# A change to a kernel

A Trainium2 kernel in raw Bass. Each change is traced through the code before it is run; then its result is given, and at the end why.

## The inputs

From the reference program:

~~~python
kernel_name = 'mk_cond_resid_d2_seqx_r8_2ae67f'
~~~

The reference program's inputs, by name, type and shape:

~~~text
x: float32 [32, 32, 128]
cond_1024: float32 [32, 128]
L0_cond_w_q: float32 [128, 128]
L0_cond_b_q: float32 [128]
L0_cond_w_k: float32 [128, 128]
L0_cond_b_k: float32 [128]
L0_cond_w_v: float32 [128, 128]
L0_cond_b_v: float32 [128]
L0_cond_w_o: float32 [128, 128]
L0_cond_b_o: float32 [128]
L0_cond_w_f1: float32 [128, 512]
L0_cond_b_f1: float32 [512]
L0_cond_w_f2: float32 [512, 128]
L0_cond_b_f2: float32 [128]
L0_cond_w_ada: float32 [128, 768]
L0_cond_b_ada: float32 [768]
L1_cond_gate_w: float32 [384, 4]
L1_cond_gate_b: float32 [4]
L1_cond_time_w: float32 [128, 8]
L1_cond_time_b: float32 [8]
L1_cond_ew1: float32 [4, 128, 512]
L1_cond_eb1: float32 [4, 512]
L1_cond_ew2: float32 [4, 512, 128]
L1_cond_eb2: float32 [4, 128]
L1_cond_sw1: float32 [128, 512]
L1_cond_sb1: float32 [512]
L1_cond_sw2: float32 [512, 128]
L1_cond_sb2: float32 [128]
~~~

## The kernel

This version passes the check below. Parts that the changes do not touch are left out, as marked.

~~~python
import math
import concourse.bass as bass
from concourse import mybir
from contextlib import ExitStack
B, S, D = 32, 32, 128
H, HD, FF = 16, 8, 512
E = 4
P = 128
TILES = B * S // P
BT = P // S
NG = 2
TG = TILES // NG
# ... lines 13 to 15 left out
NHG = H // HG
FC = FF // P
# ... lines 18 to 24 stand in the diff
R_QKV, R_BO, R_BF2, R_BG, R_GB, R_TB, R_B2 = 0, 384, 512, 640, 896, 900, 908
R_END = 908 + (E + 1) * D
def _beta(a, b):
    return math.exp(math.lgamma(a) + math.lgamma(b) - math.lgamma(a + b))
RATIO = _beta(HD / 2, 0.5) / _beta(D / 2, 0.5)
MAX_ARG = 0.9999899864196777
A = math.atanh(MAX_ARG)
TINY = 1e-30
EPS = 1e-7
def cond_resid_kernel(nc, x, consts, sels, cols, rows, w_ada, w_qkv, w_o, w_f1, w_f2, w_up, w_down, out):
# ... lines 35 to 41 left out
    with ctx:
        def sb(name, shape, dt=f32):
            return ctx.enter_context(nc.sbuf_tensor(name, shape, dt))
        def sem(name):
            return ctx.enter_context(nc.semaphore(name))
        cst = sb("cst", [P, C_END])
        sel = sb("sel", [GB, S_END])
        col = sb("col", [P, K_END])
# ... lines 50 to 54 left out
        wdn0 = sb("wdn0", [P, FC, D])
        whi = sb("whi", [P, E + 1, FF], f32r)
# ... lines 57 to 63 stand in the diff
        silu = sb("silu", [P, B])
        mod = sb("mod", [GB, NG, 2 * E])
        xin = sb("xin", [P, TILES, D])
        xres = sb("xres", [P, TILES, D])
        x1 = sb("x1", [P, TILES, D])
        xn = sb("xn", [P, TILES, D])
        x3 = xn
# ... lines 71 to 95 left out
        mv = sb("mv", [P, 2, TILES, 2])
        st = sb("st", [P, 2, 24, TILES])
        xsq = sb("xsq", [P, BT, NG])
        heads = sb("heads", [P, NG, 4, 204])
        onrm = sb("onrm", [P, 4, TILES])
# ... lines 101 to 104 left out
        gs = sb("gs", [GB, NG, 5])
        wtok = sb("wtok", [P, E, TILES])
# ... lines 107 to 113 stand in the diff
        hsq_ready hpair_ready hsum_ready hss_mm f_mm x3hi_ready x3lo_ready agg_ready mod_ready gate_mm
# ... lines 115 to 128 stand in the diff
        nc_v, nc_a, nc_t, nc_p = nc.vector, nc.scalar, nc.tensor, nc.gpsimd
        def T(g):
# ... lines 131 to 136 stand in the diff
        OB = [3, 2]
        UPB = [3, 0, 1, 2]
# ... lines 139 to 141 left out
        def oo(g, i):
            return heads[:, g].rearrange("p i w -> p (i w)")[:, i * TG * H:(i + 1) * TG * H]
# ... lines 144 to 146 left out
        def _(sp):
            for g in range(NG):
                sp.dma_start(xin[:, T(g), :], x[T(g)].rearrange("t p d -> p t d")).then_inc(x_in[g], 16)
            sp.dma_start(row[:], rows.broadcast_to([P, R_END])).then_inc(s["rows_in"], 16)
            sp.dma_start(wqkv[:], w_qkv).then_inc(s["wqkv_in"], 16)
            sp.dma_start(wo[:], w_o).then_inc(s["wmlp_in"], 16)
            sp.dma_start(wf1[:], w_f1).then_inc(s["wmlp_in"], 16)
            sp.dma_start(wf2[:], w_f2.rearrange("p (c d) -> p c d", c=FC)).then_inc(s["wmlp_in"], 16)
            def load_up(e):
                sp.dma_start(wraw[:, e, :], w_up[e]).then_inc(w_in[e], 16)
            def load_down(e):
                sp.dma_start(wdn[e], w_down[e].rearrange("p (c d) -> p c d", c=FC)).then_inc(w_in[e], 16)
            load_down(0)
            for g in range(NG):
# ... lines 161 to 168 stand in the diff
            sp.wait_ge(s["adag_ready"], 1)
            sp.dma_start(gain_dram, adag[:]).then_inc(s["gain_out"], 16)
            sp.wait_ge(s["gain_out"], 16)
            for b in range(BT):
                sp.dma_start(gain[b * S:(b + 1) * S, :, :],
                             gain_dram.rearrange("(t b) d -> b t d", b=BT)[b:b + 1].broadcast_to([S, TILES, 2 * D])) \
                    .then_inc(s["gain_in"], 16)
# ... lines 176 to 179 left out
            for g in range(NG):
                for i in range(2):
                    sp.wait_ge(s["moe_acc"][g], E + 2 + i)
                    sp.dma_start(out[half_tiles(g, i)].rearrange("t p d -> p t d"),
                                 x3[:, half_tiles(g, i), :]).then_inc(s["stored"], 16)
            sp.wait_ge(s["stored"], 16 * 2 * NG)
        @block.vector
        def _(v):
            steps = [0]
            def step(ins):
                ins.then_inc(s["vec_step"], 1)
                steps[0] += 1
            def settle():
                v.wait_ge(s["vec_step"], steps[0])
            def link(ins):
                step(ins)
                settle()
# ... lines 197 to 204 stand in the diff
                                       col[:, K_BADA + j:K_BADA + j + 1], float(j % 2), ALU.add,
                                       ALU.add).then_inc(s["adaT_ready"], 1)
            def adag_out():
                v.wait_ge(s["rows_in"], 16)
                v.wait_ge(s["ada_mm"], 2)
                nc_v.tensor_tensor(adag[:], bank[4][0:B, 0:2 * D], row[0:B, R_BG:R_BG + 2 * D],
# ... lines 211 to 258 stand in the diff
            def modulate(g, j):
                v.wait_ge(s["trans_mm"][g], nth(TRANS, f"xnT{j}"))
# ... lines 261 to 272 left out
                nc_v.tensor_tensor(y3, y3, sh, ALU.add).then_inc(s["yT_ready"][g], 1)
            def clamp_y(g, j):
                q = lambda i: st[:, j, i, T(g)]
# ... lines 276 to 283 stand in the diff
                for i, t in enumerate(tiles(g)):
                    v.wait_ge(s["qkv_mm"][g], i + 1)
                    nc_v.scalar_tensor_tensor(qkv[:, t, :], bk(g, (i + 2) % 4)[:, 0:3 * D], st[:, 0, 17, t:t + 1],
                                              row[:, R_QKV:R_QKV + 3 * D], ALU.mult, ALU.add).then_inc(s["qkv_ready"][g], 1)
            def head_sums(g):
                v.wait_ge(s["qsq_ready"][g], TG)
                h0 = heads[:, g, 0, :]
                link(nc_v.tensor_reduce(h0[:, 0:n_hd], qsq[:, g].rearrange("p (h d) -> p h d", d=HD), X, ALU.add))
                nc_v.tensor_reduce(h0[:, n_hd:n_hd + 3 * TG], h0[:, 0:n_hd].rearrange("p (w h) -> p w h", h=H),
                                   X, ALU.add).then_inc(s["vals"][g], 1)
# ... lines 294 to 300 stand in the diff
                nc_v.scalar_tensor_tensor(w3(hh(3)), w3(hh(2)), A,
                                          hh(3)[:, n_hd:n_hd + 3 * TG].unsqueeze(2).broadcast_to([P, 3 * TG, H]),
# ... lines 303 to 305 left out
                nc_v.tensor_tensor(qk[:, T(g), :].rearrange("p t (h d) -> p t h d", d=HD),
                                   qkv[:, T(g), 0:2 * D].rearrange("p t (h d) -> p t h d", d=HD),
                                   c4.unsqueeze(3).broadcast_to([P, TG, 2 * H, HD]), ALU.mult).then_inc(s["qk_ready"][g], 1)
            def clamp_v(g):
# ... lines 310 to 312 left out
                nc_v.tensor_tensor(vv, vv, c.unsqueeze(3).broadcast_to([P, TG, H, HD]), ALU.mult).then_inc(s["v_ready"][g], 1)
            def expand_q(g):
                v.wait_ge(s["trans_mm"][g], nth(TRANS, "qT"))
                hm = cst[:, C_HM:C_HM + HG].unsqueeze(1).broadcast_to([P, BT, HG]).unsqueeze(3).broadcast_to([P, BT, HG, S])
                for i in range(TG):
                    qq = bk(g, 0)[:, i * P:(i + 1) * P].rearrange("p (r s) -> p r s", s=S).unsqueeze(2) \
                        .broadcast_to([P, BT, HG, S])
                    nc_v.tensor_tensor(qexp[:, g, i * BT:(i + 1) * BT], qq, hm, ALU.mult).then_inc(s["qexp_ready"][g], 1)
# ... lines 321 to 333 stand in the diff
                                   o[:, T(g)].rearrange("p t h w -> p (t h) w")[:, :, 0:HD],
                                   oo(g, 3).unsqueeze(2).broadcast_to([P, n, HD]), ALU.mult).then_inc(s["ain_ready"][g], 1)
                link(nc_v.tensor_tensor(oo(g, 4), oo(g, 3), oo(g, 3), ALU.mult))
                link(nc_v.tensor_tensor(oo(g, 4), oo(g, 4), oo(g, 1), ALU.mult))
                nc_v.tensor_reduce(onrm[:, 0, T(g)], oo(g, 4).rearrange("p (t h) -> p t h", t=TG), X,
# ... lines 339 to 346 stand in the diff
                    nc_v.scalar_tensor_tensor(ap[:, t, :], bk(g, bnk)[:, (t % TG) * D:(t % TG + 1) * D],
                                              onrm[:, 2, t:t + 1], row[:, bias:bias + D],
                                              ALU.mult, ALU.add).then_inc(s["ap_ready"][g], 1)
                def gained(t, i):
                    v.wait_ge(s["ap_ready"][g], n0 + i + 1)
                    nc_v.tensor_tensor(gt[:, t, :], ap[:, t, :], gain[:, t, j * D:(j + 1) * D],
                                       ALU.mult).then_inc(s["gt_ready"][g], 1)
                def dot(t, i):
                    v.wait_ge(s["gt_ready"][g], n0 + i + 1)
# ... lines 356 to 358 left out
                v.wait_ge(s["gain_in"], 16 * BT)
# ... lines 360 to 369 left out
                if j == 0:
                    v.wait_ge(s["xsq_in"], 16 * TG * BT)
                link(nc_v.tensor_scalar(q(0), q(1) if j else xsq[:, :, g], float(D), None, ALU.mult))
                step(nc_v.tensor_scalar(q(3), q(0), -1.0, 1.0, ALU.mult, ALU.add))
# ... lines 374 to 397 stand in the diff
                nc_v.tensor_tensor(q(3), q(3), q(8), ALU.mult).then_inc(s["vals"][g], 1)
                link(nc_v.tensor_tensor(q(5), q(5), q(8), ALU.mult))
# ... lines 400 to 417 left out
            def hidden(g):
                v.wait_ge(s["rsb_ready"][g], 1)
                for i, c in enumerate(UPB):
                    v.wait_ge(s["up_mm"][g], i + 1)
                    nc_v.scalar_tensor_tensor(hf[:, g, i, :], rsb[:, g, :], col[:, K_BF1 + i:K_BF1 + i + 1], bk(g, c)[:, :],
                                              ALU.mult, ALU.add).then_inc(s["hf_ready"][g], 1)
            def sum_hidden(g):
                v.wait_ge(s["hsq_ready"][g], FC)
                step(nc_v.tensor_tensor(hsq[:, g, 2, :], hsq[:, g, 2, :], hsq[:, g, 3, :], ALU.add))
                v.wait_ge(s["hpair_ready"][g], 1)
                settle()
# ... lines 429 to 435 stand in the diff
                link(nc_v.tensor_tensor(mod[:, g, :], bk(g, 1)[0:GB, 8:8 + 2 * E], row[0:GB, R_TB:R_TB + 2 * E], ALU.add))
                nc_v.tensor_scalar(mod[:, g, 0:E], mod[:, g, 0:E], 1.0, None, ALU.add).then_inc(s["mod_ready"][g], 1)
            def x3_low(g):
                v.wait_ge(s["x3hi_ready"][g], 1)
                nc_v.tensor_tensor(x3lo[:, g, :], bk(g, 3)[:, :], x3hi[:, g, :].bitcast(f32),
                                   ALU.subtract).then_inc(s["x3lo_ready"][g], 1)
            def gate_inputs(g):
# ... lines 443 to 454 left out
            def gate_logits(g):
                L = lambda i: gl[:, g, i, :]
                v.wait_ge(s["gate_mm"][g], nth(GATES, "logit"))
# ... lines 458 to 461 left out
                nc_v.tensor_reduce(gs[:, g, 0:1], L(0), X, ALU.max, negate=True).then_inc(s["vals"][g], 1)
            def gate_weights(g):
# ... lines 464 to 483 left out
            def token_weights(g):
                v.wait_ge(s["gate_mm"][g], nth(GATES, "token"))
                nc_v.tensor_tensor(wtok[:, :, T(g)].rearrange("p e t -> p t e"),
                                   bk(g, 3)[:, 8:8 + E * TG].rearrange("p (t e) -> p t e", e=E),
                                   cst[:, C_WM:C_WM + E].unsqueeze(1).broadcast_to([P, TG, E]),
                                   ALU.mult).then_inc(s["wtok_ready"][g], 1)
            def accumulate(g, e):
# ... lines 491 to 511 left out
            def x_stats(g):
                v.wait_ge(x_in[g], 16)
                stats(g, 0, xin)
# ... lines 515 to 588 stand in the diff
            x3_low(1)
            gate_inputs(1)
# ... lines 591 to 601 left out
            accumulate(1, 4)
        @block.scalar
# ... lines 604 to 620 stand in the diff
            def square_y(g, j):
                a.wait_ge(s["yT_ready"][g], j + 1)
# ... lines 623 to 636 stand in the diff
            def exps(g):
                for k, i in enumerate(BANKS):
# ... lines 639 to 645 stand in the diff
                for b in range(BT):
                    rows32 = slice(b * S, (b + 1) * S)
                    act(vblk[rows32, T(g), :, b, 0:HD], qkv[rows32, T(g), 2 * D:3 * D].rearrange("p t (h d) -> p t h d", d=HD),
                        ACT.Copy).then_inc(s["vblk_ready"][g], 1)
            def copy_o(g):
# ... lines 651 to 656 left out
                act(osq[:, T(g), :].rearrange("p t (h d) -> p (t h) d", d=HD),
# ... lines 658 to 670 stand in the diff
                    t = g * TG + i
                    a.wait_ge(s[ready][g], n0 + i + 1)
                    act(qk[:, t, lane * D:(lane + 1) * D], src[:, t, :], ACT.Square,
                        accum_out=st[:, j, q, t:t + 1]).then_inc(s["sq_done"][g], 1)
                for i in range(TG + 1):
                    if i < TG:
                        square(i, ap, "ap_ready", 0, 20)
# ... lines 678 to 684 stand in the diff
            def branch_scaled(g, j):
                a.wait_ge(s["vals"][g], nth(VALS, f"beta{j}"))
                for t in tiles(g) if j == 0 else tiles(g)[1::2]:
                    act(tmp[:, t, :], gt[:, t, :], ACT.Copy, scale=st[:, j, 3, t:t + 1]).then_inc(s["xtmp_mid"][g], 1)
            def copy_rsb(g):
                a.wait_ge(s["rsb_mm"][g], 1)
                act(rsb[:, g, :], bk(g, 2)[:, :], ACT.Copy).then_inc(s["rsb_ready"][g], 1)
            def square_hidden(g):
                for c in range(FC):
                    a.wait_ge(s["hf_ready"][g], c + 1)
# ... lines 695 to 701 stand in the diff
            def gate_exp(g):
                a.wait_ge(s["vals"][g], nth(VALS, "logit"))
                act(gl[:, g, 1, :], gl[:, g, 0, :], ACT.Exp, bias=gs[:, g, 0:1]).then_inc(s["funcs"][g], 1)
            def gelu(g, e):
                if e >= 2:
                    a.wait_ge(s["moe_y"][g], e - 1)
                for c in range(FC):
                    a.wait_ge(s["moe_up"][g], e * FC + c + 1)
                    act(hT[e % 2][:, g, c, :], bk(g, (e * FC + c) % 3)[:, :], ACT.Gelu_apprx_tanh,
                        bias=col[:, K_EB1 + e * FC + c:K_EB1 + e * FC + c + 1]).then_inc(s["moe_h"][g], 1)
            a.dma_start(cst[:], consts).then_inc(s["consts_in"], 16)
            a.dma_start(col[:], cols).then_inc(s["consts_in"], 16)
# ... lines 714 to 776 stand in the diff
            tanh_norm(1, 1)
            gelu(0, 3)
# ... lines 779 to 785 left out
            gelu(1, 3)
            gelu(1, 4)
# ... lines 788 to 800 stand in the diff
                p.wait_ge(s["wtok_ready"][g], 1)
                b2 = lambda e: row[:, R_B2 + e * D:R_B2 + (e + 1) * D].unsqueeze(1).broadcast_to([P, TG, D])
                prod = yT[:, g, :].rearrange("p (t d) -> p t d", d=D)
                for e in range(E + 1):
# ... lines 805 to 808 left out
                    if e:
                        p.wait_ge(s["bias_ready"][g], min(2 * e, 2 * E - 1))
                        nc_p.tensor_tensor(bacc[:, T(g), :], bacc[:, T(g), :], prod if e < E else b2(E), ALU.add) \
# ... lines 812 to 825 stand in the diff
                nc_p.tensor_tensor(hsq[:, g, 0, :], hsq[:, g, 0, :], hsq[:, g, 1, :], ALU.add).then_inc(s["hpair_ready"][g], 1)
            def add_x(g):
                p.wait_ge(xres_in[g], 16 * TG)
                for i, t in enumerate(tiles(g)[1::2]):
# ... lines 830 to 850 stand in the diff
            def ada():
# ... lines 852 to 860 left out
            def transpose_group(dst, src, g):
                for i, t in enumerate(tiles(g)):
                    last = tr(dst[:, i * P:(i + 1) * P], src[:, t, :], ident)
                last.then_inc(s["trans_mm"][g], 1)
            def norm_rows(g, j):
                pe.wait_ge(s["ones_ready"], 1)
                pe.wait_ge(s["ysq_ready"][g], j + 1)
                if j == 1:
                    pe.wait_ge(s["silu_ready"], 1)
# ... lines 870 to 873 left out
                last.then_inc(s["yss_mm"][g], 1)
            def xn_transposed(g, j):
                pe.wait_ge(s["xn_even"][g], (j + 1) * TG // 2)
# ... lines 877 to 895 left out
            def transpose_qk(g):
                pe.wait_ge(s["qk_ready"][g], 1)
                for half in range(2):
                    transpose_group(bk(g, half), qk[:, :, half * D:(half + 1) * D], g)
            def scores(g):
# ... lines 901 to 912 left out
            def weigh_v(g):
# ... lines 914 to 924 left out
            def transpose_ain(g):
                pe.wait_ge(s["ain_ready"][g], 1)
                transpose_group(bk(g, 2), ain, g)
            def project_out(g):
                pe.wait_ge(s["wmlp_in"], 48)
                pe.wait_ge(s["ainT_ready"][g], 1)
                for t in range(TG):
                    last = mm(bk(g, 3)[:, t * D:(t + 1) * D], ainT[:, g, t * P:(t + 1) * P], wo[:], start=True, stop=True)
                last.then_inc(s["ap_mm"][g], 1)
# ... lines 934 to 951 left out
            def hidden_norms(g):
                pe.wait_ge(s["hsum_ready"][g], 1)
                for t in range(TG):
                    last = mm(bk(g, 1)[:, t:t + 1], hsq[:, g, 0, t * P:(t + 1) * P], ones[:], start=True, stop=True)
                last.then_inc(s["hss_mm"][g], 1)
# ... lines 957 to 963 left out
            def transpose_x3(g):
                pe.wait_ge(s["x3_ready"][g], TG)
                transpose_group(bk(g, 3), x3, g)
            def gate(g):
# ... lines 968 to 973 left out
            def token_weights(g):
# ... lines 975 to 980 left out
            def up(g, e):
# ... lines 982 to 1010 left out
            norm_rows(0, 0)
# ... lines 1012 to 1052 stand in the diff
            down(0, 1)
            up(0, 3)
# ... lines 1055 to 1065 stand in the diff
            up(1, 3)
            down(1, 2)
# ... lines 1068 to 1072 left out
def _constants(np):
# ... lines 1074 to 1078 left out
    keep[SEG:2 * SEG, 1] = 0
    keep[0:SEG, 2] = 0
# ... lines 1081 to 1086 stand in the diff
def kernel(**inputs):
    import numpy as np
# ... lines 1089 to 1124 left out
~~~

## The check

Each version is built for the chip and then run in the instruction-level simulator with its race detector on. The run must end, and the outputs must be finite and agree with the reference within bounds. A version can fail by a data race, a semaphore race, a deadlock, NaN or inf, wrong values, a read of memory that it has not written, or a refusal by the build. The simulator fills memory that was never written with NaN and refuses most reads of bytes that still belong to an earlier tile.

## Change 1, to the kernel above

~~~diff
--- before.py
+++ after.py
@@ -18,7 +18,7 @@
 VW = HD + 1
 SEG = 10
 TAIL = S - 2 * SEG
-C_ID, C_HM, C_WM, C_TRI, C_TINY, C_END = 0, 128, 132, 136, 152, 153
+C_ID, C_HM, C_WM, C_TRI, C_TINY, C_EPS, C_LNA, C_END = 0, 128, 132, 136, 152, 153, 154, 155
 S_SEL, S_END = 0, 512
 K_COND, K_BADA, K_BF1, K_EB1, K_GW, K_TW = 0, 32, 36, 40, 60, 72
 K_END = 80
@@ -57,7 +57,6 @@
         wlo = sb("wlo", [P, E + 1, FF], f32r)
         ident = cst[:, C_ID:C_ID + P]
         ones = sb("ones", [P, 1])
-        half = sb("half", [P, 1])
         adaT = sb("adaT", [P, 4, B])
         adag = sb("adag", [B, 2 * D])
         gain = sb("gain", [P, TILES, 2 * D])
@@ -107,7 +106,7 @@
         bacc = ain
         bank = [ctx.enter_context(nc.psum_tensor(f"bank{i}", [P, 512], f32)) for i in range(8)]
         gain_dram = nc.dram_tensor("gain_dram", (B, 2 * D), f32, kind="Internal").ap()
-        both = """trans_mm xn_even xn_odd vals funcs rms_ready yT_ready ysq_ready yss_mm
+        both = """trans_mm xn_even xn_odd vals funcs yT_ready ysq_ready yss_mm
         qkv_mm qkv_ready qsq_ready c_ready v_ready vz_ready vblk_ready qk_ready kT_ready qexp_ready sc_mm p_ready
         o_mm o_ready osq_ready ain_ready ainT_ready ap_mm ap_ready gt_ready sq_done
         xtmp_mid xtmp_even xtmp_odd x1_ready x3_ready rs_ready rsb_mm rsb_ready up_mm hf_ready
@@ -115,14 +114,18 @@
         w_ready wtok_ready bias_ready moe_up moe_h moe_y moe_acc""".split()
         s = {n: [sem(f"{n}{g}") for g in range(NG)] for n in both}
         once = """consts_in wada_in sels_in rows_in wqkv_in wmlp_in ones_ready ada_mm adaT_ready adag_ready
-        gain_out gain_in xsq_in silu_e silu_ready vones_ready split stored vec_step pool_step""".split()
+        gain_out gain_in xsq_in silu_e silu_ready vones_ready split stored vec_step act_step pool_step""".split()
         s.update({n: sem(n) for n in once})
+        ln_vals = [sem(f"ln_vals{k}") for k in range(NG + 1)]
+        ln_funcs = [sem(f"ln_funcs{k}") for k in range(NG + 1)]
         x_in = [sem(f"x_in{g}") for g in range(NG)]
         xres_in = [sem(f"xres_in{g}") for g in range(NG)]
         w_in = [sem(f"w_in{e}") for e in range(E + 1)]
         TRANS = "xnT0 qT kT ainT xnT1 x3T".split()
-        VALS = "mean0 m0 var0 nb0 head out tok n0 beta0 mean1 m1 var1 nb1 n1 beta1 logit".split()
-        FUNCS = "ln0 rstd0 y0 head out tok a0 th0 ln1 rstd1 y1 h a1 th1 gexp".split()
+        VALS = "head out tok n0 beta0 n1 beta1 logit".split()
+        LN_VALS = "mean clip var shift".split()
+        FUNCS = "y0 head out tok a0 th0 y1 h a1 th1 gexp".split()
+        LN_FUNCS = "norm log rstd".split()
         GATES = "logit token".split()
         def nth(names, name):
             return names.index(name) + 1
@@ -131,6 +134,10 @@
             return slice(g * TG, (g + 1) * TG)
         def tiles(g):
             return range(g * TG, (g + 1) * TG)
+        def norm_tiles(k):
+            return range(TILES) if k == 0 else tiles(k - 1)
+        def NT(k):
+            return slice(0, TILES) if k == 0 else T(k - 1)
         def bk(g, i):
             return bank[4 * g + i]
         BANKS = [2, 3, 1, 0]
@@ -161,8 +168,7 @@
                 for t in range(TG):
                     sp.dma_start(xres[t * S:(t + 1) * S, T(g), :],
                                  x[g * TG + t].rearrange("(b q) d -> q b d", b=BT)).then_inc(xres_in[g], 16)
-            for g in range(NG):
-                sp.wait_ge(s["vals"][g], nth(VALS, "mean0"))
+            sp.wait_ge(ln_vals[0], nth(LN_VALS, "mean"))
             for t in range(TG):
                 for b in range(BT):
                     sp.dma_start(xsq[t * S:(t + 1) * S, b, :], st[b * S:(b + 1) * S, 0, 1, t::TG], allow_slow_non_contiguous=True).then_inc(s["xsq_in"], 16)
@@ -197,8 +203,8 @@
             def once_ones():
                 nc_v.memset(ones[:], 1.0).then_inc(s["ones_ready"], 1)
                 nc_v.memset(vblk[:, T(0)], 0.0).then_inc(s["vz_ready"][0], 1)
+            def adaT_out():
                 v.wait_ge(s["consts_in"], 32)
-            def adaT_out():
                 v.wait_ge(s["ada_mm"], 1)
                 for j in range(4):
                     nc_v.tensor_scalar(adaT[:, j, :], bank[0][:, j * B:(j + 1) * B],
@@ -211,48 +217,47 @@
                                    ALU.add).then_inc(s["adag_ready"], 1)
             def silu_out():
                 v.wait_ge(s["silu_e"], 1)
-                link(nc_v.tensor_scalar(silu[:], silu[:], 1.0, None, ALU.add))
-                link(nc_v.reciprocal(silu[:], silu[:]))
                 nc_v.tensor_tensor(silu[:], silu[:], col[:, K_COND:K_COND + B], ALU.mult).then_inc(s["silu_ready"], 1)
             def stats(g, j, src):
                 for t in tiles(g):
                     step(nc_v.bn_stats(bst[:, j, t, :], src[:, t, :]))
-            def mean_square(g, j):
-                q = lambda i: st[:, j, i, T(g)]
+            def mean_square(k):
+                j = min(k, 1)
+                q = lambda i: st[:, j, i, NT(k)]
                 settle()
-                for t in tiles(g):
+                for t in norm_tiles(k):
                     step(nc_v.bn_aggr(mv[:, j, t, :], bst[:, j, t, :]))
                 settle()
-                link(nc_v.tensor_tensor(q(0), mv[:, j, T(g), 0], mv[:, j, T(g), 0], ALU.mult))
-                nc_v.scalar_tensor_tensor(q(1), q(0), TINY, mv[:, j, T(g), 1], ALU.add, ALU.add) \
-                    .then_inc(s["vals"][g], 1)
-            def log_small(g, j):
-                q = lambda i: st[:, j, i, T(g)]
-                v.wait_ge(s["rms_ready"][g], j + 1)
-                nc_v.tensor_scalar(q(3), q(2), D ** 0.5, MAX_ARG, ALU.mult, ALU.min).then_inc(s["vals"][g], 1)
-                link(nc_v.reciprocal(q(4), q(2)))
-                v.wait_ge(s["vals"][g], nth(VALS, f"m{j}"))
-                link(nc_v.tensor_tensor(q(5), q(3), q(3), ALU.mult))
-                link(nc_v.tensor_scalar(q(6), q(5), 1.0 / 5, 1.0 / 3, ALU.mult, ALU.add))
-                link(nc_v.tensor_tensor(q(6), q(6), q(5), ALU.mult))
-                step(nc_v.tensor_scalar(q(6), q(6), 1.0, None, ALU.add))
+                link(nc_v.tensor_tensor(q(0), mv[:, j, NT(k), 0], mv[:, j, NT(k), 0], ALU.mult))
+                nc_v.scalar_tensor_tensor(q(1), q(0), TINY, mv[:, j, NT(k), 1], ALU.add, ALU.add) \
+                    .then_inc(ln_vals[k], 1)
+            def log_small(k):
+                q = lambda i: st[:, min(k, 1), i, NT(k)]
+                v.wait_ge(ln_funcs[k], nth(LN_FUNCS, "norm"))
+                nc_v.tensor_scalar(q(3), q(2), MAX_ARG, None, ALU.min).then_inc(ln_vals[k], 1)
+                v.wait_ge(ln_vals[k], nth(LN_VALS, "clip"))
+                step(nc_v.tensor_tensor(q(5), q(3), q(3), ALU.mult))
                 step(nc_v.tensor_scalar(q(7), q(3), 0.05, None, ALU.is_lt))
-            def log_factor(g, j):
-                q = lambda i: st[:, j, i, T(g)]
-                v.wait_ge(s["funcs"][g], nth(FUNCS, f"ln{j}"))
+                settle()
+                link(nc_v.scalar_tensor_tensor(q(6), q(5), 5.0 / 3, q(5), ALU.add, ALU.mult))
+                step(nc_v.tensor_scalar(q(6), q(6), 1.0 / 5, 1.0, ALU.mult, ALU.add))
+            def log_factor(k):
+                j = min(k, 1)
+                q = lambda i: st[:, j, i, NT(k)]
+                v.wait_ge(ln_funcs[k], nth(LN_FUNCS, "log"))
                 link(nc_v.tensor_tensor(q(10), q(8), q(9), ALU.subtract))
-                link(nc_v.scalar_tensor_tensor(q(11), q(10), 0.5 * D ** -0.5, q(4), ALU.mult, ALU.mult))
+                link(nc_v.scalar_tensor_tensor(q(11), q(10), 0.5, q(4), ALU.mult, ALU.mult))
                 link(nc_v.copy_predicated(q(11), q(7).bitcast(u32), q(6)))
-                link(nc_v.reciprocal(q(12), q(11)))
-                link(nc_v.tensor_tensor(q(12), q(12), q(12), ALU.mult))
-                nc_v.scalar_tensor_tensor(q(13), q(12), 1e-6, mv[:, j, T(g), 1], ALU.mult,
-                                          ALU.add).then_inc(s["vals"][g], 1)
+                link(nc_v.tensor_tensor(q(12), q(11), q(11), ALU.mult))
+                nc_v.tensor_tensor(q(13), q(12), mv[:, j, NT(k), 1], ALU.mult).then_inc(ln_vals[k], 1)
+            def shift(k):
+                j = min(k, 1)
+                q = lambda i: st[:, j, i, NT(k)]
+                v.wait_ge(ln_funcs[k], nth(LN_FUNCS, "rstd"))
+                link(nc_v.tensor_tensor(q(15), q(14), q(11), ALU.mult))
+                nc_v.scalar_tensor_tensor(q(16), mv[:, j, NT(k), 0], -1.0, q(15), ALU.mult,
+                                          ALU.mult).then_inc(ln_vals[k], 1)
             def normalise(g, j, src):
-                q = lambda i: st[:, j, i, T(g)]
-                v.wait_ge(s["funcs"][g], nth(FUNCS, f"rstd{j}"))
-                link(nc_v.reciprocal(q(15), q(14)))
-                nc_v.scalar_tensor_tensor(q(16), mv[:, j, T(g), 0], -1.0, q(15), ALU.mult,
-                                          ALU.mult).then_inc(s["vals"][g], 1)
                 for t in tiles(g)[::2]:
                     nc_v.tensor_scalar(xn[:, t, :], src[:, t, :], mv[:, j, t, 0:1], st[:, j, 15, t:t + 1],
                                        ALU.subtract, ALU.mult).then_inc(s["xn_even"][g], 1)
@@ -276,8 +281,7 @@
                 v.wait_ge(s["funcs"][g], nth(FUNCS, f"y{j}"))
                 if j == 1:
                     nc_v.tensor_scalar(q(18), q(0), 1.0 / A, 1.0, ALU.mult, ALU.max).then_inc(s["rs_ready"][g], 1)
-                link(nc_v.reciprocal(q(17), q(0)))
-                link(nc_v.tensor_scalar(q(17), q(17), A, 1.0, ALU.mult, ALU.min))
+                step(nc_v.tensor_scalar(q(17), q(2), A, 1.0, ALU.mult, ALU.min))
             n_hd = TG * 3 * H
             def project(g):
                 v.wait_ge(s["rows_in"], 16)
@@ -294,7 +298,6 @@
             def head_clamps(g):
                 hh = lambda i: heads[:, g, i, :]
                 v.wait_ge(s["funcs"][g], nth(FUNCS, "head"))
-                link(nc_v.reciprocal(hh(2), hh(1)))
                 link(nc_v.tensor_scalar(hh(3)[:, n_hd:n_hd + 3 * TG], hh(2)[:, n_hd:n_hd + 3 * TG], A * RATIO, RATIO,
                                         ALU.mult, ALU.min))
                 w3 = lambda z: z[:, 0:n_hd].rearrange("p (w h) -> p w h", h=H)
@@ -321,13 +324,13 @@
             def head_squares(g):
                 ov = o[:, T(g)].rearrange("p t h w -> p (t h) w")
                 v.wait_ge(s["o_ready"][g], 2)
-                step(nc_v.reciprocal(oo(g, 0).unsqueeze(2), ov[:, :, HD:VW]))
                 v.wait_ge(s["osq_ready"][g], 1)
                 nc_v.tensor_reduce(oo(g, 1), osq[:, T(g), :].rearrange("p t (h d) -> p (t h) d", d=HD), X,
                                    ALU.add).then_inc(s["vals"][g], 1)
+                step(nc_v.reciprocal(oo(g, 0).unsqueeze(2), ov[:, :, HD:VW]))
             def heads_out(g):
                 v.wait_ge(s["funcs"][g], nth(FUNCS, "out"))
-                link(nc_v.reciprocal(oo(g, 3), oo(g, 2)))
+                settle()
                 link(nc_v.scalar_tensor_tensor(oo(g, 3), oo(g, 3), A, oo(g, 0), ALU.mult, ALU.min))
                 n = TG * H
                 nc_v.tensor_tensor(ain[:, T(g), :].rearrange("p t (h d) -> p (t h) d", d=HD),
@@ -339,8 +342,7 @@
                                    ALU.add).then_inc(s["vals"][g], 1)
             def token_clamp(g):
                 v.wait_ge(s["funcs"][g], nth(FUNCS, "tok"))
-                link(nc_v.reciprocal(onrm[:, 2, T(g)], onrm[:, 1, T(g)]))
-                link(nc_v.tensor_scalar(onrm[:, 2, T(g)], onrm[:, 2, T(g)], A, 1.0 / RATIO, ALU.mult, ALU.min))
+                link(nc_v.tensor_scalar(onrm[:, 2, T(g)], onrm[:, 1, T(g)], A, 1.0 / RATIO, ALU.mult, ALU.min))
             def branch_out(g, j, bnk, mm_done, bias, res):
                 n0 = j * TG
                 def project_out(t):
@@ -374,24 +376,19 @@
             def branch_norm(g, j):
                 q = lambda i: st[:, j, i, T(g)]
                 v.wait_ge(s["funcs"][g], nth(FUNCS, f"a{j}"))
-                step(nc_v.reciprocal(q(22), q(20)))
-                step(nc_v.reciprocal(q(23), q(21)))
-                settle()
-                link(nc_v.tensor_scalar(q(22), q(22), A, 1.0, ALU.mult, ALU.min))
-                nc_v.tensor_tensor(q(20), q(22), q(21), ALU.mult).then_inc(s["vals"][g], 1)
+                nc_v.scalar_tensor_tensor(q(20), q(20), 1.0, q(21), ALU.min, ALU.mult).then_inc(s["vals"][g], 1)
             def mobius(g, j, res, dst):
                 q = lambda i: st[:, j, i, T(g)]
                 v.wait_ge(s["funcs"][g], nth(FUNCS, f"th{j}"))
                 step(nc_v.tensor_tensor(q(4), q(22), q(23), ALU.mult))
                 step(nc_v.tensor_tensor(q(5), q(22), q(22), ALU.mult))
                 settle()
-                step(nc_v.tensor_tensor(q(6), q(4), q(19), ALU.mult))
+                step(nc_v.scalar_tensor_tensor(q(6), q(4), 2.0, q(19), ALU.mult, ALU.mult))
+                step(nc_v.tensor_tensor(q(8), q(0), q(5), ALU.mult))
                 step(nc_v.tensor_tensor(q(3), q(3), q(4), ALU.mult))
-                step(nc_v.tensor_tensor(q(8), q(0), q(5), ALU.mult))
                 settle()
-                link(nc_v.tensor_scalar(q(6), q(6), 2.0, 1.0, ALU.mult, ALU.add))
-                step(nc_v.tensor_tensor(q(8), q(6), q(8), ALU.add))
-                step(nc_v.tensor_tensor(q(5), q(6), q(5), ALU.add))
+                step(nc_v.scalar_tensor_tensor(q(8), q(6), 1.0, q(8), ALU.add, ALU.add))
+                step(nc_v.scalar_tensor_tensor(q(5), q(6), 1.0, q(5), ALU.add, ALU.add))
                 settle()
                 link(nc_v.tensor_scalar(q(8), q(8), EPS, None, ALU.max))
                 link(nc_v.reciprocal(q(8), q(8)))
@@ -429,7 +426,6 @@
                 nc_v.tensor_tensor(hsq[:, g, 0, :], hsq[:, g, 0, :], hsq[:, g, 2, :], ALU.add).then_inc(s["hsum_ready"][g], 1)
             def hidden_clamp(g):
                 v.wait_ge(s["funcs"][g], nth(FUNCS, "h"))
-                link(nc_v.reciprocal(onrm[:, 1, T(g)], onrm[:, 3, T(g)]))
                 link(nc_v.scalar_tensor_tensor(onrm[:, 2, T(g)], onrm[:, 1, T(g)], A, st[:, 1, 17, T(g)], ALU.mult, ALU.min))
             def modulation(g):
                 v.wait_ge(s["funcs"][g], nth(FUNCS, "y1"))
@@ -515,74 +511,74 @@
             once_ones()
             x_stats(0)
             x_stats(1)
-            mean_square(1, 0)
-            mean_square(0, 0)
-            log_small(1, 0)
-            log_small(0, 0)
+            mean_square(0)
+            log_small(0)
             adaT_out()
-            log_factor(0, 0)
+            log_factor(0)
+            shift(0)
+            normalise(0, 0, xin)
+            normalise(1, 0, xin)
+            modulate(0, 0)
             adag_out()
-            normalise(0, 0, xin)
-            modulate(0, 0)
-            log_factor(1, 0)
-            normalise(1, 0, xin)
             clamp_y(0, 0)
             project(0)
+            head_sums(0)
             modulate(1, 0)
-            head_sums(0)
             head_clamps(0)
             clamp_v(0)
-            silu_out()
             expand_q(0)
             clamp_y(1, 0)
             project(1)
+            silu_out()
+            head_squares(0)
+            heads_out(0)
             head_sums(1)
+            token_clamp(0)
             head_clamps(1)
             clamp_v(1)
-            head_squares(0)
-            heads_out(0)
-            token_clamp(0)
             branch_out(0, 0, 3, "ap_mm", R_BO, xres)
+            branch_norm(0, 0)
             expand_q(1)
-            branch_norm(0, 0)
             mobius(0, 0, xres, x1)
-            mean_square(0, 1)
-            log_small(0, 1)
-            log_factor(0, 1)
+            mean_square(1)
+            log_small(1)
+            log_factor(1)
+            shift(1)
             normalise(0, 1, x1)
             modulate(0, 1)
-            head_squares(1)
-            heads_out(1)
             clamp_y(0, 1)
             modulation(0)
+            head_squares(1)
+            hidden(0)
+            heads_out(1)
+            sum_hidden(0)
             token_clamp(1)
             branch_out(1, 0, 3, "ap_mm", R_BO, xres)
+            hidden_clamp(0)
             branch_norm(1, 0)
-            hidden(0)
+            branch_out(0, 1, 0, "f_mm", R_BF2, x1)
+            branch_norm(0, 1)
             mobius(1, 0, xres, x1)
-            mean_square(1, 1)
-            sum_hidden(0)
-            log_small(1, 1)
-            log_factor(1, 1)
-            hidden_clamp(0)
+            mobius(0, 1, x1, x3)
+            mean_square(2)
+            log_small(2)
+            x3_low(0)
+            gate_inputs(0)
+            log_factor(2)
+            shift(2)
             normalise(1, 1, x1)
-            branch_out(0, 1, 0, "f_mm", R_BF2, x1)
+            gate_logits(0)
             modulate(1, 1)
-            branch_norm(0, 1)
-            mobius(0, 1, x1, x3)
+            gate_weights(0)
             clamp_y(1, 1)
             modulation(1)
-            x3_low(0)
-            gate_inputs(0)
+            token_weights(0)
             hidden(1)
-            gate_logits(0)
-            gate_weights(0)
             sum_hidden(1)
-            token_weights(0)
+            accumulate(0, 0)
             hidden_clamp(1)
             branch_out(1, 1, 0, "f_mm", R_BF2, x1)
             branch_norm(1, 1)
-            accumulate(0, 0)
             accumulate(0, 1)
             mobius(1, 1, x1, x3)
             accumulate(0, 2)
@@ -604,17 +600,36 @@
         def _(a):
             act = nc_a.activation
             tiny = cst[:, C_TINY:C_TINY + 1]
-            def logs(g, j):
-                q = lambda i: st[:, j, i, T(g)]
-                a.wait_ge(s["vals"][g], nth(VALS, f"m{j}"))
+            log_a = cst[:, C_LNA:C_LNA + 1]
+            eps = cst[:, C_EPS:C_EPS + 1]
+            steps = [0]
+            def link(ins):
+                ins.then_inc(s["act_step"], 1)
+                steps[0] += 1
+                a.wait_ge(s["act_step"], steps[0])
+            def log_tables():
+                nc_a.preload_act_table_set("natural_log_exp_and_others")
+            def tanh_tables():
+                nc_a.preload_act_table_set("exp_and_others")
+            def norms(k):
+                q = lambda i: st[:, min(k, 1), i, NT(k)]
+                a.wait_ge(ln_vals[k], nth(LN_VALS, "mean"))
+                link(act(q(9), q(1), ACT.Ln, scale=float(D)))
+                act(q(4), q(9), ACT.Exp, scale=-0.5)
+                act(q(2), q(9), ACT.Exp, scale=0.5).then_inc(ln_funcs[k], 1)
+            def logs(k):
+                q = lambda i: st[:, min(k, 1), i, NT(k)]
+                a.wait_ge(ln_vals[k], nth(LN_VALS, "clip"))
                 act(q(8), q(3), ACT.Ln, scale=1.0, bias=1.0)
-                act(q(9), q(3), ACT.Ln, scale=-1.0, bias=1.0).then_inc(s["funcs"][g], 1)
-            def rstd(g, j):
-                q = lambda i: st[:, j, i, T(g)]
-                a.wait_ge(s["vals"][g], nth(VALS, f"var{j}"))
-                act(q(14), q(13), ACT.Sqrt).then_inc(s["funcs"][g], 1)
+                act(q(9), q(3), ACT.Ln, scale=-1.0, bias=1.0).then_inc(ln_funcs[k], 1)
+            def rstd(k):
+                q = lambda i: st[:, min(k, 1), i, NT(k)]
+                a.wait_ge(ln_vals[k], nth(LN_VALS, "var"))
+                link(act(q(14), q(13), ACT.Ln, bias=eps))
+                act(q(14), q(14), ACT.Exp, scale=-0.5).then_inc(ln_funcs[k], 1)
             def normalise(g, j, src):
-                a.wait_ge(s["vals"][g], nth(VALS, f"nb{j}"))
+                k = 0 if j == 0 else g + 1
+                a.wait_ge(ln_vals[k], nth(LN_VALS, "shift"))
                 for t in tiles(g)[1::2]:
                     act(xn[:, t, :], src[:, t, :], ACT.Identity, scale=st[:, j, 15, t:t + 1],
                         bias=st[:, j, 16, t:t + 1]).then_inc(s["xn_odd"][g], 1)
@@ -623,14 +638,19 @@
                 act(ysq[:, g, :], yT[:, g, :], ACT.Square).then_inc(s["ysq_ready"][g], 1)
             def norm_y(g, j):
                 a.wait_ge(s["yss_mm"][g], j + 1)
-                act(st[:, j, 0, T(g)], bk(g, 1)[:, 0:TG], ACT.Sqrt, bias=tiny).then_inc(s["funcs"][g], 1)
+                q = lambda i: st[:, j, i, T(g)]
+                link(act(q(9), bk(g, 1)[:, 0:TG], ACT.Ln, bias=tiny))
+                if j == 1:
+                    act(q(0), q(9), ACT.Exp, scale=0.5)
+                act(q(2), q(9), ACT.Exp, scale=-0.5).then_inc(s["funcs"][g], 1)
             def square_qkv(g):
                 for i, t in enumerate(tiles(g)):
                     a.wait_ge(s["qkv_ready"][g], i + 1)
                     act(qsq[:, g, i * 3 * D:(i + 1) * 3 * D], qkv[:, t, :], ACT.Square).then_inc(s["qsq_ready"][g], 1)
             def head_norms(g):
                 a.wait_ge(s["vals"][g], nth(VALS, "head"))
-                act(heads[:, g, 1, :], heads[:, g, 0, :], ACT.Sqrt, bias=tiny).then_inc(s["funcs"][g], 1)
+                link(act(heads[:, g, 1, :], heads[:, g, 0, :], ACT.Ln, bias=tiny))
+                act(heads[:, g, 2, :], heads[:, g, 1, :], ACT.Exp, scale=-0.5).then_inc(s["funcs"][g], 1)
             def copy_kT(g):
                 a.wait_ge(s["trans_mm"][g], nth(TRANS, "kT"))
                 act(kT[:, g, :], bk(g, 1)[:, :], ACT.Copy).then_inc(s["kT_ready"][g], 1)
@@ -639,7 +659,9 @@
                     a.wait_ge(s["sc_mm"][g], 1 if k < 3 else 2)
                     act(prob[:, g, i, :], bk(g, i)[:, :], ACT.Exp, scale=HD ** -0.5).then_inc(s["p_ready"][g], 1)
             def silu_exp():
-                act(silu[:], col[:, K_COND:K_COND + B], ACT.Exp, scale=-1.0).then_inc(s["silu_e"], 1)
+                link(act(silu[:], col[:, K_COND:K_COND + B], ACT.Exp, scale=-1.0))
+                link(act(silu[:], silu[:], ACT.Ln, bias=1.0))
+                act(silu[:], silu[:], ACT.Exp, scale=-1.0).then_inc(s["silu_e"], 1)
             def place_v(g):
                 a.wait_ge(s["v_ready"][g], 1)
                 a.wait_ge(s["vz_ready"][g], 1)
@@ -658,13 +680,15 @@
                     o[:, T(g)].rearrange("p t h w -> p (t h) w")[:, :, 0:HD], ACT.Square).then_inc(s["osq_ready"][g], 1)
             def out_norms(g):
                 a.wait_ge(s["vals"][g], nth(VALS, "out"))
-                act(oo(g, 2), oo(g, 1), ACT.Sqrt, bias=tiny).then_inc(s["funcs"][g], 1)
+                link(act(oo(g, 2), oo(g, 1), ACT.Ln, bias=tiny))
+                act(oo(g, 3), oo(g, 2), ACT.Exp, scale=-0.5).then_inc(s["funcs"][g], 1)
             def copy_ainT(g):
                 a.wait_ge(s["trans_mm"][g], nth(TRANS, "ainT"))
                 act(ainT[:, g, :], bk(g, 2)[:, :], ACT.Copy).then_inc(s["ainT_ready"][g], 1)
             def token_norms(g):
                 a.wait_ge(s["vals"][g], nth(VALS, "tok"))
-                act(onrm[:, 1, T(g)], onrm[:, 0, T(g)], ACT.Sqrt, bias=tiny).then_inc(s["funcs"][g], 1)
+                link(act(onrm[:, 1, T(g)], onrm[:, 0, T(g)], ACT.Ln, bias=tiny))
+                act(onrm[:, 1, T(g)], onrm[:, 1, T(g)], ACT.Exp, scale=-0.5).then_inc(s["funcs"][g], 1)
             def branch_squares(g, j):
                 n0 = j * TG
                 def square(i, src, ready, lane, q):
@@ -678,7 +702,11 @@
                     if i:
                         square(i - 1, gt, "gt_ready", 1, 21)
                 a.wait_ge(s["sq_done"][g], 2 * (n0 + TG))
-                act(st[:, j, 20:22, T(g)], st[:, j, 20:22, T(g)], ACT.Sqrt, bias=tiny).then_inc(s["funcs"][g], 1)
+                q = lambda i: st[:, j, i, T(g)]
+                link(act(st[:, j, 9:11, T(g)], st[:, j, 20:22, T(g)], ACT.Ln, bias=tiny))
+                act(q(21), q(10), ACT.Exp, scale=0.5)
+                act(q(20), q(9), ACT.Exp, scale=-0.5, bias=log_a)
+                act(q(23), q(10), ACT.Exp, scale=-0.5).then_inc(s["funcs"][g], 1)
             def tanh_norm(g, j):
                 a.wait_ge(s["vals"][g], nth(VALS, f"n{j}"))
                 act(st[:, j, 22, T(g)], st[:, j, 20, T(g)], ACT.Tanh).then_inc(s["funcs"][g], 1)
@@ -695,7 +723,8 @@
                     act(hsq[:, g, c, :], hf[:, g, c, :], ACT.Square).then_inc(s["hsq_ready"][g], 1)
             def hidden_norms(g):
                 a.wait_ge(s["hss_mm"][g], 1)
-                act(onrm[:, 3, T(g)], bk(g, 1)[:, 0:TG], ACT.Sqrt, bias=tiny).then_inc(s["funcs"][g], 1)
+                link(act(onrm[:, 3, T(g)], bk(g, 1)[:, 0:TG], ACT.Ln, bias=tiny))
+                act(onrm[:, 1, T(g)], onrm[:, 3, T(g)], ACT.Exp, scale=-0.5).then_inc(s["funcs"][g], 1)
             def x3_high(g):
                 a.wait_ge(s["trans_mm"][g], nth(TRANS, "x3T"))
                 act(x3hi[:, g, :], bk(g, 3)[:, :], ACT.Copy).then_inc(s["x3hi_ready"][g], 1)
@@ -714,63 +743,70 @@
             a.dma_start(wada, w_ada).then_inc(s["wada_in"], 16)
             a.dma_start(sel[:], sels).then_inc(s["sels_in"], 16)
             a.wait_ge(s["consts_in"], 32)
+            log_tables()
             silu_exp()
-            logs(0, 0)
-            rstd(0, 0)
+            norms(0)
+            logs(0)
+            rstd(0)
             normalise(0, 0, xin)
-            logs(1, 0)
+            normalise(1, 0, xin)
             square_y(0, 0)
-            rstd(1, 0)
-            normalise(1, 0, xin)
             norm_y(0, 0)
             square_qkv(0)
             square_y(1, 0)
             head_norms(0)
             norm_y(1, 0)
             copy_kT(0)
-            square_qkv(1)
-            head_norms(1)
             place_v(0)
             exps(0)
             copy_o(0)
+            square_qkv(1)
             out_norms(0)
-            copy_kT(1)
+            head_norms(1)
             copy_ainT(0)
             token_norms(0)
             branch_squares(0, 0)
+            tanh_tables()
+            copy_kT(1)
+            place_v(1)
             tanh_norm(0, 0)
             branch_scaled(0, 0)
-            place_v(1)
+            log_tables()
             exps(1)
-            logs(0, 1)
-            rstd(0, 1)
+            norms(1)
+            logs(1)
+            rstd(1)
             normalise(0, 1, x1)
+            square_y(0, 1)
             copy_o(1)
+            norm_y(0, 1)
             out_norms(1)
-            square_y(0, 1)
-            norm_y(0, 1)
             copy_ainT(1)
+            copy_rsb(0)
+            square_hidden(0)
             token_norms(1)
+            hidden_norms(0)
             branch_squares(1, 0)
-            copy_rsb(0)
+            branch_squares(0, 1)
+            tanh_tables()
             tanh_norm(1, 0)
-            square_hidden(0)
+            tanh_norm(0, 1)
             branch_scaled(1, 0)
-            logs(1, 1)
-            hidden_norms(0)
-            rstd(1, 1)
+            branch_scaled(0, 1)
+            log_tables()
+            norms(2)
+            x3_high(0)
+            logs(2)
+            rstd(2)
             normalise(1, 1, x1)
-            branch_squares(0, 1)
-            tanh_norm(0, 1)
             square_y(1, 1)
-            branch_scaled(0, 1)
+            gate_exp(0)
             norm_y(1, 1)
-            x3_high(0)
+            gelu(0, 0)
             copy_rsb(1)
-            gelu(0, 0)
-            gate_exp(0)
             square_hidden(1)
             gelu(0, 1)
+            log_tables()
             hidden_norms(1)
             branch_squares(1, 1)
             gelu(0, 2)
@@ -788,13 +824,11 @@
         @block.gpsimd
         def _(p):
             def start():
-                nc_p.memset(half[:], 0.5).then_inc(s["pool_step"], 1)
                 nc_p.memset(vblk[:, T(1)], 0.0).then_inc(s["vz_ready"][1], 1)
                 p.wait_ge(s["vz_ready"][0], 1)
                 p.wait_ge(s["vz_ready"][1], 1)
                 for b in range(BT):
                     nc_p.memset(vblk[b * S:(b + 1) * S, :, :, b, HD:VW], 1.0).then_inc(s["vones_ready"], 1)
-                p.wait_ge(s["pool_step"], 1)
                 p.wait_ge(s["vones_ready"], BT)
             def biases(g):
                 p.wait_ge(s["rows_in"], 16)
@@ -812,14 +846,10 @@
                             .then_inc(s["bias_ready"][g], 1)
                         if e < E - 1:
                             p.wait_ge(s["bias_ready"][g], 2 * e + 1)
-            def root_mean_square(g, j):
-                p.wait_ge(s["vals"][g], nth(VALS, f"mean{j}"))
-                nc_p.tensor_tensor(st[:, j, 2, T(g)], st[:, j, 1, T(g)], half[:].broadcast_to([P, TG]), ALU.pow) \
-                    .then_inc(s["rms_ready"][g], 1)
             def split_up(e):
                 p.wait_ge(w_in[e], 32)
                 nc_p.tensor_copy(whi[:, e, :], wraw[:, e, :]).then_inc(s["pool_step"], 1)
-                p.wait_ge(s["pool_step"], e + 2)
+                p.wait_ge(s["pool_step"], e + 1)
                 nc_p.tensor_tensor(wlo[:, e, :], wraw[:, e, :], whi[:, e, :].bitcast(f32), ALU.subtract).then_inc(s["split"], 1)
             def pair_squares(g):
                 p.wait_ge(s["hsq_ready"][g], 2)
@@ -830,21 +860,17 @@
                     p.wait_ge(s["xtmp_mid"][g], TG + i + 1)
                     nc_p.tensor_tensor(tmp[:, t, :], tmp[:, t, :], xres[:, t, :], ALU.add).then_inc(s["xtmp_odd"][g], 1)
             start()
-            root_mean_square(1, 0)
-            root_mean_square(0, 0)
             split_up(0)
             split_up(1)
             split_up(2)
-            root_mean_square(0, 1)
-            pair_squares(0)
-            root_mean_square(1, 1)
-            add_x(0)
             split_up(3)
             split_up(4)
+            pair_squares(0)
+            add_x(0)
             pair_squares(1)
             add_x(1)
+            biases(0)
             biases(1)
-            biases(0)
         @block.tensor
         def _(pe):
             mm, tr = nc_t.matmul, nc_t.transpose
@@ -1012,41 +1038,41 @@
             project_first(0)
             project_last(0)
             xn_transposed(1, 0)
+            transpose_qk(0)
             norm_rows(1, 0)
+            scores(0)
             project_first(1)
             project_last(1)
-            transpose_qk(0)
-            scores(0)
             weigh_v(0)
-            transpose_qk(1)
             transpose_ain(0)
             project_out(0)
+            transpose_qk(1)
             scores(1)
-            weigh_v(1)
             xn_transposed(0, 1)
             up_mlp(0, (0,))
             up_mlp(0, (1,))
             norm_rows(0, 1)
-            transpose_ain(1)
-            project_out(1)
+            weigh_v(1)
             spread_rs(0)
             up_mlp2(0)
             up_mlp3(0)
+            transpose_ain(1)
+            project_out(1)
             mlp_out(0)
             hidden_norms(0)
+            transpose_x3(0)
             xn_transposed(1, 1)
             up_mlp(1, (0,))
             norm_rows(1, 1)
+            gate(0)
+            up(0, 0)
+            token_weights(0)
             up_mlp(1, (1,))
-            transpose_x3(0)
             spread_rs(1)
             up_mlp2(1)
-            up(0, 0)
             up_mlp3(1)
-            gate(0)
+            up(0, 1)
             mlp_out(1)
-            up(0, 1)
-            token_weights(0)
             hidden_norms(1)
             down(0, 0)
             up(0, 2)
@@ -1055,11 +1081,11 @@
             down(0, 2)
             transpose_x3(1)
             up(0, 4)
+            gate(1)
             up(1, 0)
-            gate(1)
+            token_weights(1)
             down(0, 3)
             up(1, 1)
-            token_weights(1)
             down(1, 0)
             up(1, 2)
             down(1, 1)
@@ -1081,6 +1107,8 @@
     c[:, C_WM:C_WM + E] = np.tile(keep, (BT, 1))
     c[:, C_TRI:C_TRI + E * E] = np.tril(np.ones((E, E)), -1).reshape(1, -1)
     c[:, C_TINY] = TINY
+    c[:, C_EPS] = 1e-6
+    c[:, C_LNA] = math.log(A)
     m = np.zeros((GB, S_END), np.float32)
     m[:, S_SEL:S_SEL + GT] = np.arange(GT)[None, :] // S == np.arange(GB)[:, None]
     return c, m
~~~

### Trace

1. Hunks in the diff's order:
   - constants: `C_EPS`, `C_LNA`, `C_END` = 155; `half` is removed.
   - semaphores: `rms_ready` goes; `act_step`, `ln_vals[0..2]` and `ln_funcs[0..2]` arrive; VALS and FUNCS are shortened; `norm_tiles` and `NT` are new.
   - sync: the `xsq` loads wait on `ln_vals[0]`.
   - vector start: the `consts_in` wait moves into `adaT_out`; `silu_out` loses two links.
   - vector norm: `mean_square`, `log_small`, `log_factor` and `shift` work per k on `st` rows 0 to 16.
   - `clamp_y`: two links on `st` row 17 become one `step` that reads row 2.
   - head, out, token, branch and hidden clamps lose reciprocals; `mobius` fuses operations.
   - vector order is rearranged.
   - scalar: Sqrt becomes Ln then Exp, with `link` on `act_step`, table preloads and a new order.
   - gpsimd: `root_mean_square` and one `pool_step` increment go.
   - tensor: group order changes; `_constants` fills two columns.

2. Constants. `C_EPS` = 153 and `C_LNA` = 154 lie inside `C_END` = 155, and `c[:, C_EPS] = 1e-6` and `c[:, C_LNA] = math.log(A)` write them. Scalar waits for `consts_in` 32 before its first activation. Every byte of the new bias operands therefore exists before use.

3. Counters for `ln_vals[k]`: `mean_square` gives 1, the clip in `log_small` gives 2, `log_factor` gives 3 and `shift` gives 4. This matches "mean clip var shift". For `ln_funcs[k]`, `norms`, `logs` and `rstd` give 1, 2 and 3. Each count has one incrementing engine, in program order.

4. VALS for g=0: `head_sums` 1, `head_squares` 2, `heads_out` 3, `branch_norm` 4, `mobius` 5, then 6 and 7, and `gate_logits` 8. FUNCS for g=0: norm_y 1, head 2, out 3, token 4, branch 5, tanh 6, norm_y 7, hidden 8, branch 9, tanh 10, gate_exp 11. Both agree with the lists. For g=1 the scalar order also gives y0, head, out, tok, a0, th0, y1, h, a1, th1.

5. Norm arithmetic. `norms` writes q9 = ln(D·ms), q4 = 1/norm and q2 = norm. q6 is ((q5 + 5/3)·q5)/5 + 1 = 1 + q5/3 + q5²/5, the old series. q13 = f²·var and q15 = f/sqrt(f²·var + 1e-6), equal to the old form. Does `log_factor` read q6 too early? Its first `link` settles every step, including q6, before `copy_predicated`. That is ordered.

6. Scalar dependent pairs. `link(act(q(9), ... Ln ...))` waits for `act_step` before the Exp, and the same holds for `rstd`, the head, out and token norms, silu and `branch_squares`. The Exp into q4 has no increment of its own, but the next Exp on the same strict FIFO queue carries `ln_funcs`, and vector reads q4 only after the later "log" count.

7. `branch_norm` and `mobius`. Scalar supplies q20 = A/|ap|, q21 = |gt| and q23 = 1/|gt|. `min(q20, 1)·q21` keeps the old product. In `mobius`, (q4·2)·q19 is settled, then 1 is added in both fused sums, so the values agree. q8 and q5 are read after `settle()`.

8. `head_squares` now ends with `step(nc_v.reciprocal(oo(g, 0)...))`. Its reader in `heads_out` is preceded by `settle()`. That suspicion closes on the added line.

9. `clamp_y` and its reader. The old pair was `link(reciprocal q17)` and `link(tensor_scalar q17)`, the second of which waited before returning. Now the last line is:
   `step(nc_v.tensor_scalar(q(17), q(2), A, 1.0, ALU.mult, ALU.min))`.
   `step` only increments `vec_step`; it does not wait. Who waits before the first read of row 17?

10. The vector order is `clamp_y(0, 0)` then `project(0)`. The latter runs `v.wait_ge(s["rows_in"], 16)`, then for i=0, t=0 `v.wait_ge(s["qkv_mm"][g], 1)`, then `scalar_tensor_tensor(qkv[:, 0, :], bk(0, 2)..., st[:, 0, 17, 0:1], ...)`. `project` is printed whole and holds no `settle()`. For j=0 the `rs_ready` branch is skipped, so the q17 write and its read as a pointer scalar are adjacent Vector instructions.

11. Could `qkv_mm` order them indirectly? q17 increments only `vec_step`. Row 17 enters only at evacuation, as a per-token scale, and the PE product is formed from `yT`, which `modulate` released earlier. `rows_in` comes from a DMA. Neither wait follows completion of the q17 write, so no chain exists through tensor, scalar or sync.

12. Does program order suffice? The Trainium skill's VectorE page says that the DRAIN does not make a same-engine read-after-write safe, and that a `[P,1]` statistic used as the next operation's per-partition scalar was read stale in every trial without a semaphore. This is that form. At i=0 the write of `st[:, 0, 17, 0:4]` and the read of column 0 are unordered. At i=1, 2 and 3 the only waits are again `qkv_mm` 2, 3 and 4, so no `vec_step` wait arrives by the last trip. `clamp_y(1, 0)` and `project(1)` repeat the pattern on columns 4 to 7.

13. For j=1, `clamp_y(0, 1)` is followed by `modulation(0)`, whose `link` settles before `hidden_clamp` reads `st[:, 1, 17, ...]`. Only the j=0 path is exposed.

14. Remaining places. `split_up(e)` waits for `pool_step` e+1, right once the memset of `half` is gone. For order, scalar `copy_kT(1)` needs PE `transpose_qk(1)`, which follows `project_out(0)` and needs only `copy_ainT(0)`, issued earlier. PE `weigh_v(1)` follows `norm_rows(0, 1)`, whose `square_y(0, 1)` stands before `copy_o(1)`. No cycle appears in the printed lines. `gelu` after `log_tables()` depends on how the builder places loads, which is not printed.

15. Weighing: the q17 write against the pointer-scalar read in `project(0)` lacks any ordering wait on every schedule, and comes early in the run. No arithmetic, counter or order fault was found ahead of it. The race detector is expected to stop there, on SBUF `st` row 17.

Verdict before the run: it fails with a data race (chance of passing: 5 in 100).

### Result

The version failed with a data race.

~~~text
RaceCondition: Single-core race (core 0)
READ(st) without proper synchronization with prior op WRITE(st) which is DVE instruction #44, but this READ is only synchronized with DVE instructions through #42.
Prior Instruction I-179 : DVE TensorScalarPtr wait:S[funcs0]>=1 out=[dt.float32@st_set+136:[[384, 128], [1, 4]]] in=[dt.float32@st_set+16:[[384, 128], [1, 4]], 6.10235526389634, 1] op0=AluOpType.mult reverse0=False op1=AluOpType.min reverse1=False apply_transpose=False is_tensor_scalar_addr=False is_scalar_tensor_tensor=False is_tensor_tensor_scan=False negate_second_output=False  update:S[vec_step]++1
Current Instruction I-182 : DVE TensorScalarPtr wait:S[qkv_mm0]>=1 out=[dt.float32@qkv_set:[[3072, 128], [1, 384]]] in=[dt.float32@bank2_set:[[512, 128], [1, 384]], dt.float32@st_set+136:[[384, 128], [1, 1]], dt.float32@row_set:[[1548, 128], [1, 384]]] op0=AluOpType.mult reverse0=False op1=AluOpType.add reverse1=False apply_transpose=False is_tensor_scalar_addr=False is_scalar_tensor_tensor=True is_tensor_tensor_scan=False negate_second_output=False  update:S[qkv_ready0]++1
~~~

## Trying a fix

Steps 9 to 12 found the race: DVE #44, I-179, writes `st` row 17 and I-182 in `project(0)` reads it, synchronized only through #42. `clamp_y` must settle. Beyond the trace, `copy_ainT(1)` before `copy_rsb(0)` and `gate_logits(0)` before `modulate(1, 1)` each close a wait cycle, contradicting step 14.

~~~diff
--- before.py
+++ after.py
@@ -282,5 +282,5 @@
                 if j == 1:
                     nc_v.tensor_scalar(q(18), q(0), 1.0 / A, 1.0, ALU.mult, ALU.max).then_inc(s["rs_ready"][g], 1)
-                step(nc_v.tensor_scalar(q(17), q(2), A, 1.0, ALU.mult, ALU.min))
+                link(nc_v.tensor_scalar(q(17), q(2), A, 1.0, ALU.mult, ALU.min))
             n_hd = TG * 3 * H
             def project(g):
@@ -568,6 +568,6 @@
             shift(2)
             normalise(1, 1, x1)
+            modulate(1, 1)
             gate_logits(0)
-            modulate(1, 1)
             gate_weights(0)
             clamp_y(1, 1)
@@ -782,6 +782,6 @@
             norm_y(0, 1)
             out_norms(1)
+            copy_rsb(0)
             copy_ainT(1)
-            copy_rsb(0)
             square_hidden(0)
             token_norms(1)
~~~

`link` waits for the row 17 write with no count changed. The swaps break two cycles: vector `hidden(0)` waited for `copy_rsb(0)`, whose predecessor needed the later `heads_out(1)`; `gate_logits(0)` needed PE `gate(0)`, which stands after `norm_rows(1, 1)` and hence needs `modulate(1, 1)`. The risk is another cycle through left-out lines, likely around PE `token_weights(1)` before `down(0, 3)`, or a late weight load holding `split_up(4)`. Chance of passing: 62 in 100.

The patched version passed the check.

The run confirms that the one `link` and the two swaps together pass the check; the patched version was not run on a chip. The `link` cures the race and keeps the shortened clamp, but Vector now waits there even at j=1, where `modulation` already settles. "`clamp_y` must settle" is too strong: a `settle()` before the loop of `project` would do. Neither swap was tested alone, and both forecast risks guessed at left-out lines.

## Why change 1 failed

The deciding rule is in the Trainium skill's VectorE page: same-engine program order does not make a read-after-write safe. That page measured a `[P,1]` statistic from `tensor_reduce`, used as the next operation's scalar, read stale in every trial. Before change 1, the `link` around the second q17 operation gave the wait. A chip is at risk above all in the first trip (not run); later trips have an intervening DVE op, which removed the staleness in that page's measurements.

The trace in hindsight. Steps 9 to 12 decided the race and hold.

Step 14 is false where it says "No cycle appears in the printed lines." The printed waits `rsb_ready` in `hidden`, `ain_ready` in `transpose_ain` and `trans_mm` in `copy_ainT` close one. The other also rests on left-out lines of `gate`, which likely raise `gate_mm`. The failing run stopped at the race, so no run showed either cycle.

Step 14 is also false where it says PE `transpose_qk(1)` "needs only `copy_ainT(0)`". `transpose_qk` itself waits for `qk_ready[1]` ≥ 1, and `project_out(0)` before it also waits for `wmlp_in` 48. `qk_ready[1]` depends on `head_norms(1)`, which scalar issues before `copy_kT(1)`, so no cycle arises there. The patched version keeps `log_tables()` before `hidden_norms(1)`, which settles step 14's doubt on table placement for the check.

To carry over. When a fused operation replaces a waiting `link` with a counting-only `step`, find the first reader on the same Vector queue and require a completion wait that covers the write, especially where the reader takes it as a pointer scalar. When queues are reordered, follow each wait to its producer and then to everything that stands before that producer on its own queue.
